# A change to a kernel

A Trainium2 kernel in raw Bass. Each change is traced through the code before it is run; then its result is given, and at the end why.

## The inputs

From the reference program:

~~~python
kernel_name = 'mk_adaln_d4_jaxref_r8_5e1dcc'
~~~

The reference program's inputs, by name, type and shape:

~~~text
L0_attn_hidden_states: float32 [4, 512, 256]
L0_attn_conv_w: float32 [8192, 1, 4]
L0_attn_w_qkv: float32 [256, 8192]
L0_attn_w_z: float32 [256, 4096]
L0_attn_w_b: float32 [256, 32]
L0_attn_w_a: float32 [256, 32]
L0_attn_w_out: float32 [4096, 256]
L0_attn_dt_bias: float32 [32]
L0_attn_A_log: float32 [32]
L0_attn_norm_w: float32 [128]
L0_ffn_gate_w: float32 [16, 256]
L0_ffn_w1: bfloat16 [16, 176, 256]
L0_ffn_w2: bfloat16 [16, 256, 176]
L0_ffn_w3: bfloat16 [16, 176, 256]
L0_ffn_sw1: bfloat16 [352, 256]
L0_ffn_sw2: bfloat16 [256, 352]
L0_ffn_sw3: bfloat16 [352, 256]
L0_c: float32 [4, 256]
L0_wmod: float32 [256, 1536]
L1_attn_wq: float32 [256, 3072]
L1_attn_wkv_a: float32 [256, 128]
L1_attn_kv_norm_w: float32 [64]
L1_attn_wkv_b: float32 [64, 4096]
L1_attn_wo: float32 [2048, 256]
L1_ffn_wq_gate: int32 [704, 256]
L1_ffn_s_gate: float32 [704]
L1_ffn_wq_up: int32 [704, 256]
L1_ffn_s_up: float32 [704]
L1_ffn_wq_down: int32 [256, 704]
L1_ffn_s_down: float32 [256]
L1_c: float32 [4, 256]
L1_wmod: float32 [256, 1536]
L2_attn_Wq_w: float32 [256, 256]
L2_attn_Wq_b: float32 [256]
L2_attn_Wo_w: float32 [256, 256]
L2_attn_Wo_b: float32 [256]
L2_attn_rms_w: float32 [256]
L2_ffn_select_weight: float32 [8, 256, 8]
L2_ffn_select_mean_diff: float32 [8, 256]
L2_ffn_imp_center: float32 [8]
L2_ffn_imp_slope: float32 [8]
L2_ffn_lora_update: float32 [8, 256, 8]
L2_ffn_lora_degen: float32 [8, 256, 8]
L2_ffn_bias_w: float32 [8, 256]
L2_ffn_debias_w: float32 [8, 256]
L2_c: float32 [4, 256]
L2_wmod: float32 [256, 1536]
L3_attn_Wq: float32 [256, 256]
L3_attn_Wk: float32 [256, 256]
L3_attn_Wv: float32 [256, 256]
L3_attn_Wo: float32 [256, 256]
L3_ffn_W1: float32 [1024, 256]
L3_ffn_W2: float32 [256, 1024]
L3_ffn_W3: float32 [1024, 256]
L3_c: float32 [4, 256]
L3_wmod: float32 [256, 1536]
~~~

## The kernel

This version passes the check below. Parts that the changes do not touch are left out, as marked.

~~~python
from contextlib import ExitStack
import numpy as np
import concourse.bass as bass
from concourse import mybir
ALU = mybir.AluOpType
ACT = mybir.ActivationFunctionType
AX_X = mybir.AxisListType.X
F32 = mybir.dt.float32
BF16 = mybir.dt.bfloat16
I32 = mybir.dt.int32
P = 128
NB, S, D = 4, 512, 256
# ... lines 13 to 15 left out
HALF = P // 2
# ... lines 17 to 37 left out
class Phase:
# ... lines 39 to 49 left out
    def clear(self):
        ids = sorted(s.num for s in self.sems)
        start = ids[0]
        for a, b in zip(ids, ids[1:] + [None]):
# ... lines 54 to 104 left out
def modulations(k, later):
    nc, d = k.nc, k.dram
    with Phase(nc, "mod") as ph:
# ... lines 108 to 121 left out
        with nc.Block() as block:
# ... lines 123 to 136 left out
            def _(act):
# ... lines 138 to 140 left out
                def broadcast(l):
                    for kk in range(KD):
                        for b in range(NB):
                            last = act.activation(cbc[:, l, kk, b, :], k.ones[:, :], ACT.Copy,
# ... lines 145 to 147 left out
                for l in range(LAYERS):
                    if l + 1 < LAYERS:
                        broadcast(l + 1)
                    for n in range(4):
                        act.wait_ge(gates, 4 * l + n + 1)
                        after(act, gates_kept, 4 * (l - 1) + n + 1)
                        act.activation(raw[:, n, :], k.bank[1 + n][:, :], ACT.Copy, scale=4.0).then_inc(raw_s, 1)
# ... lines 155 to 391 left out
HEADS = range(RPH)
# ... lines 393 to 402 left out
def delta_pipeline(k, ph, gates, rates):
# ... lines 404 to 426 left out
    kkm = sb("kkm", [P, NB, P])
# ... lines 428 to 431 left out
    inj, et, vs, ttb = per("inj"), per("et"), per("vs"), per("ttb")
# ... lines 433 to 435 left out
    c0, c_odd, c_even, off = small("c0"), small("c_odd"), small("c_even"), small("off")
    turn = [sb(f"turned{j}", [P, 4, NB, HALF]) for j in HEADS]
# ... lines 438 to 440 left out
    names = """ar_in t_flip t_vt t_ks t_z t_qs t_pu t_ku t_yt a_ct a_c a_inv a_t11 a_xs a_u12 a_vs a_zs a_ms a_yt
        v_et v_u v_t v_w v_t0 v_x0 v_u2 v_qs v_o v_y v_s v_y2 p_in p_nt p_pt p_sd""".split()
    hs = [{n: sem(f"{n}{j}") for n in names} for j in HEADS]
# ... lines 444 to 446 left out
    halves = (slice(0, HALF), slice(HALF, P))
    LO, HI = halves
    TS, CT, EYE = (3, 0, 2, 0, 2, 0), 1, 3
    MOVED = (slice(1, 4, 2), slice(0, 2), slice(1, 3), slice(0, 2))
    T_AT = (1, 0, 1, 0, 0)
    def power(i, j):
        return c0[j] if i == 0 else c_odd[j] if i % 2 else c_even[j]
    def target(j, p):
        return halves[p if j == 0 else 1 - p]
# ... lines 456 to 476 left out
    def pow_bank(j):
        return bank[S_BANK[j]][:, 0:NB * HALF].rearrange("p (b n) -> p b n", b=NB)
    def turn_bank(j):
        return bank[Q_BANK[j]][:, :].rearrange("p (b a n) -> p b a n", b=NB, a=2)
# ... lines 481 to 507 left out
        if m == 0:
            pe.wait_ge(s["v_cv"], count(q, V_ITEMS))
        elif m == 4:
            pe.wait_ge(s["a_sq"], turned(q, NC))
        else:
            pe.wait_ge(s["a_z"], 2 * NC * q + m)
        for i in range(2):
            for kk in range(KD):
                last = pe.matmul(bank[PJ_B][:, i * D:(i + 1) * D],
                                 k.hT[:, kk, 2 * (m % 2) + i, m // 2 * P:(m // 2 + 1) * P],
                                 wvz[:, kk, RPH * DH:], start=(kk == 0), stop=(kk == KD - 1))
        last.then_inc(s["t_zp"], 1)
    def turn_kq(pe, q, n):
        if n == 0:
            after(pe, s["a_z"], 2 * NC * q + 4)
            pe.wait_ge(s["a_si"], count(q, V_ITEMS + K_ITEMS))
        if n == NC:
            after(pe, s["a_z"], 2 * NC * q + 8)
            pe.wait_ge(s["a_si"], count(q, ITEMS))
        after(pe, s["a_sq"], turned(q, n) if n % NC or q < 0 else 0)
        f = key if n < NC else query
        each_turned(pe, PJ_B, lambda b: f((q + 1) % 2, n % NC, b)).then_inc(s["t_kq"], 1)
    def rec_free(pe, t, j):
        if t >= 0 and t % NC:
            pe.wait_ge(hs[j]["v_s"], open_chunks(t))
        elif t >= 0:
            pe.wait_ge(hs[j]["v_o"], carried(t))
    def kk_prod(pe, t):
        rec_free(pe, t, 0)
        par, c = next_par(t), next_chunk(t)
        each(pe, R_BANK[0], lambda b: key(par, c, b), lambda b: key(par, c, b)).then_inc(s["t_kk"], 1)
    def qk_prod(pe, t):
        rec_free(pe, t, 1)
        par, c = next_par(t), next_chunk(t)
        each(pe, R_BANK[1], lambda b: key(par, c, b), lambda b: query(par, c, b)).then_inc(s["t_qk"], 1)
    def flip(pe, t):
        for j in HEADS:
            after(pe, hs[j]["v_u"], t)
            after(pe, hs[j]["a_u12"], t)
            for b in range(NB):
                for p in halves:
                    last = pe.matmul(pow_bank(j)[p, b, :], c0[j][p, b, :], turn[j][p, EYE, b, :], start=True, stop=True)
            last.then_inc(hs[j]["t_flip"], 1)
    def next_power(pe, t, i):
        for j in HEADS:
            pe.wait_ge(hs[j]["a_ct"], 5 * t + i + 1)
            after(pe, hs[j]["a_c"], 4 * t + i if i else 0)
        for b in range(NB):
            for p in range(2):
                for j in HEADS:
                    last = pe.matmul(pow_bank(j)[target(j, p), b, :], turn[j][halves[p], CT, b, :], power(i, j)[halves[p], b, :],
                                     start=True, stop=True)
        last.then_inc(s["t_c"], 1)
    def next_turned(pe, t, i):
        for j in HEADS:
            if i:
                pe.wait_ge(hs[j]["v_t"], 5 * t + i)
            else:
                after(pe, hs[j]["a_xs"], t)
        for b in range(NB):
            for p in range(2):
                for j in HEADS:
                    if i < 4:
                        out, moved = turn_bank(j)[target(j, p), b, :, :], turn[j][halves[p], MOVED[i], b, :]
                    else:
                        out, moved = turn_bank(j)[target(j, p), b, T_AT[i], :], turn[j][halves[p], TS[i], b, :]
                    last = pe.matmul(out, power(i, j)[halves[p], b, :], moved, start=True, stop=True)
        last.then_inc(s["t_q"], 1)
    def inverse(pe, t):
        for j in HEADS:
# ... lines 578 to 586 stand in the diff
                for j in HEADS:
                    last = pe.matmul(pow_bank(j)[target(j, p), b, :], turn[j][halves[p], TS[5], b, :], c_odd[j][halves[p], b, :],
                                     start=True, stop=True)
        last.then_inc(s["t_inv"], 1)
    def corner_left(pe, t):
# ... lines 592 to 606 stand in the diff
        if c == 0:
            pe.wait_ge(s["a_si"], count(t // NC, V_ITEMS))
        after(pe, s["v_acc"], t)
        each_turned(pe, R_BANK[j], lambda b: vr[:, j, b, c * P:(c + 1) * P]).then_inc(hs[j]["t_vt"], 1)
    def ks(pe, t, j):
        par, c = rec_par(t), rec_chunk(t)
        pe.wait_ge(hs[j]["a_vs"], t + 1)
        after(pe, hs[j]["v_s"], open_chunks(t - 1))
        each(pe, R_BANK[j], lambda b: key(par, c, b), lambda b: St[j][:, b, :]).then_inc(hs[j]["t_ks"], 1)
    def z_prod(pe, t, j):
        h, c = hs[j], rec_chunk(t)
        if c:
            pe.wait_ge(h["v_x0"], carried(t))
        else:
            pe.wait_ge(h["a_vs"], t + 1)
        after(pe, h["a_u12"], t)
        src = x0[j] if c else vs[j]
        each(pe, R_BANK[j], lambda b: ttb[j][:, b, :], lambda b: src[:, b, :]).then_inc(h["t_z"], 1)
    def qs(pe, t, j):
        par, c = rec_par(t), rec_chunk(t)
        pe.wait_ge(hs[j]["a_zs"], t + 1)
        each(pe, R_BANK[j], lambda b: query(par, c, b), lambda b: St[j][:, b, :]).then_inc(hs[j]["t_qs"], 1)
    def pu(pe, t, j):
        h = hs[j]
        pe.wait_ge(h["a_zs"], t + 1)
        if rec_chunk(t):
            pe.wait_ge(h["v_qs"], carried(t))
        after(pe, h["p_pt"], t)
        each(pe, R_BANK[j], lambda b: pto[j][:, b, :], lambda b: zz[j][:, b, :]).then_inc(h["t_pu"], 1)
    def ku(pe, t, j):
        h, par, c = hs[j], rec_par(t), rec_chunk(t)
        pe.wait_ge(h["v_u2"], open_chunks(t))
        if c:
            pe.wait_ge(h["v_o"], carried(t))
        else:
            pe.wait_ge(h["v_y"], t + 1)
        each(pe, R_BANK[j], lambda b: kt[:, par, c, b, :], lambda b: x0[j][:, b, :]).then_inc(h["t_ku"], 1)
    def y_turn(pe, t, j, more=True):
        h = hs[j]
        pe.wait_ge(h["v_y2"], t + 1)
        if more:
            pe.wait_ge(s["a_qk"] if j else s["v_kk"], t + 1)
        each_turned(pe, R_BANK[j], lambda b: yy[j][:, b, :]).then_inc(h["t_yt"], 1)
    def w_out(pe, t, j):
        c = rec_chunk(t)
        for i in HEADS: pe.wait_ge(hs[i]["a_yt"], t + 1)
        if c == 0:
            pe.wait_ge(s["p_wb"], t // NC + 1)
        for b in range(NB):
            last = pe.matmul(bank[R_BANK[b // 2]][:, (b % 2) * D:(b % 2 + 1) * D], ww[j][:, b, :],
                             wob[:, j, b, :], start=(j == 0 and b % 2 == 0), stop=(j == RPH - 1 and b % 2 == 1),
                             skip_group_check=True)
        if j == RPH - 1:
            last.then_inc(s["t_wo"], 1)
    def tensor_stage(pe, t):
        q, a = t // NC, t % NC
        old = rec_chunk(t) > 0
        flip(pe, t)
        if a == 0: project(pe, q, 0)
        if a == 1: project_z(pe, q, 0)
        if a == 2: project(pe, q, 12)
        if a == 3: project_z(pe, q, 6)
        for j in HEADS: v_turn(pe, t, j)
        next_power(pe, t, 0)
        next_turned(pe, t, 0)
        if old:
            for j in HEADS: ks(pe, t, j)
        if a == 0: project(pe, q, 1)
        if a == 1: project(pe, q, 8)
        if a == 2: project(pe, q, 13)
# ... lines 677 to 702 left out
        if a == 3: turn_kq(pe, q, 6)
        next_power(pe, t, 4)
        next_turned(pe, t, 4)
        if a:
            for j in HEADS: ku(pe, t, j)
        if a == 0:
            project(pe, q, 5)
            project(pe, q, 6)
        if a == 1: project_z(pe, q, 3)
        if a == 2:
            turn_kq(pe, q, 2)
            turn_kq(pe, q, 3)
        if a == 3: turn_kq(pe, q, 7)
        inverse(pe, t)
        kk_prod(pe, t)
        qk_prod(pe, t)
        if a == 1: project(pe, q, 11)
        if a == 2: project_z(pe, q, 4)
        corner_left(pe, t)
        for j in HEADS: y_turn(pe, t, j)
        if a == 0: project(pe, q, 7)
        if a == 2: project_z(pe, q, 5)
        corner(pe, t)
        for j in HEADS: w_out(pe, t, j)
    def tap(act, q, n):
        N = count(q, n)
        act.wait_ge(s["t_pj"], N + 1)
        if n % NB == 0 and n < V_ITEMS:
            act.wait_ge(hs[n // NB]["t_vt"], NC * q + 1)
        if n == V_ITEMS and q >= 0:
            for j in HEADS: act.wait_ge(hs[j]["t_ks"], carried(NC * q))
        if n == V_ITEMS + K_ITEMS and q >= 0:
            for j in HEADS: act.wait_ge(hs[j]["t_qs"], carried(NC * q))
        act.activation(raw(q, n), pj_bank(n), ACT.Copy, scale=taps(n)[:, TAPS - 1:TAPS]).then_inc(s["a_pj"], 1)
    def silu(act, q, n):
        N = count(q, n)
        act.wait_ge(s["v_cv"], N + 1)
        act.activation(raw(q, n), raw(q, n), ACT.Silu).then_inc(s["a_si"], 1)
    def silu_z(act, q, m):
        act.wait_ge(s["t_zp"], 2 * NC * q + m + 1)
        for j in HEADS: after(act, hs[j]["v_y"], NC * q + m // 2)
        out = zs[:, m // 2 % 2, 2 * (m % 2):2 * (m % 2) + 2, :, :].rearrange("p b j n -> p (b j n)")
        act.activation(out, bank[PJ_B][:, :], ACT.Silu).then_inc(s["a_z"], 1)
    def squares(act, q, n):
        par, N = (q + 1) % 2, turned(q, n)
        act.wait_ge(s["t_kq"], N + 1)
        if n < NC - 1:
            act.activation(kt[:, par, n, :, :], b4(PJ_B), ACT.Copy)
        if q >= 0:
            act.wait_ge(s["t_wo"], NC * q + (2 if n < NC else 3))
        after(act, s["v_ss"], N - 1)
        act.activation(ww[n % 2][:, :, :], b4(PJ_B), ACT.Square).then_inc(s["a_sq"], 1)
    def v_scaled(act, t, j):
        h, par, c = hs[j], rec_par(t), rec_chunk(t)
        act.wait_ge(h["t_vt"], t + 1)
        if c == 0:
            after(act, s["p_vec"], t // NC)
        after(act, h["t_z"], t)
        after(act, h["v_x0"], carried(t - 1))
        for b in range(NB):
            last = act.activation(vs[j][:, b, :], bank[R_BANK[j]][:, b * P:(b + 1) * P], ACT.Copy,
                                  scale=vsc[:, par, c, b:b + 1])
        last.then_inc(h["a_vs"], 1)
    def turned_start(act, t, j):
        act.wait_ge(hs[j]["t_flip"], t + 1)
        act.activation(turn[j][:, CT, :, :], pow_bank(j), ACT.Copy).then_inc(hs[j]["a_ct"], 1)
    def keep_power(act, t, i, j):
        act.wait_ge(s["t_c"], 5 * t + i + 1)
        act.activation(power(i + 1, j)[:, :, :], pow_bank(j), ACT.Copy).then_inc(hs[j]["a_c"], 1)
    def keep_turned(act, t, i, j):
        act.wait_ge(s["t_q"], 5 * t + i + 1)
# ... lines 774 to 792 stand in the diff
        act.activation(qkm[:, :, :], b4(R_BANK[1]), ACT.Copy).then_inc(s["a_qk"], 1)
    def z_copy(act, t, j):
        h = hs[j]
        act.wait_ge(h["t_z"], t + 1)
        after(act, h["t_pu"], t)
        after(act, h["v_u2"], open_chunks(t - 1))
        act.activation(zz[j][:, :, :], b4(R_BANK[j]), ACT.Copy).then_inc(h["a_zs"], 1)
    def mean_sq(act, t, j):
        h = hs[j]
        act.wait_ge(h["v_y"], t + 1)
        after(act, s["p_rho"], t)
        for b in range(NB):
            last = act.activation(zz[j][:, b, :], yy[j][:, b, :], ACT.Square, accum_out=ms[:, j, b:b + 1])
        last.then_inc(h["a_ms"], 1)
    def y_copy(act, t, j):
        q, a = t // NC, t % NC
        act.wait_ge(hs[j]["t_yt"], t + 1)
        if a > 1:
            act.wait_ge(s["v_ss"], turned(q, NC if a == 2 else 2 * NC))
        act.activation(ww[j][:, :, :], b4(R_BANK[j]), ACT.Copy).then_inc(hs[j]["a_yt"], 1)
    def scalar_stage(act, t):
        q, a = t // NC, t % NC
        for j in HEADS: turned_start(act, t, j)
        for j in HEADS: v_scaled(act, t, j)
        if a == 0: tap(act, q, 0)
        if a == 1: silu_z(act, q, 0)
        if a == 2: tap(act, q, 12)
        if a == 3: silu_z(act, q, 6)
        for j in HEADS: keep_power(act, t, 0, j)
        for j in HEADS: keep_turned(act, t, 0, j)
        if a == 0: tap(act, q, 1)
        if a == 1: tap(act, q, 8)
        if a == 2: tap(act, q, 13)
        if a == 3: silu_z(act, q, 7)
        for j in HEADS: keep_power(act, t, 1, j)
        for j in HEADS: keep_turned(act, t, 1, j)
        for j in HEADS: z_copy(act, t, j)
        if a == 0:
            silu(act, q, 0)
            tap(act, q, 2)
        if a == 1: silu_z(act, q, 1)
        if a == 2:
            silu(act, q, 12)
            squares(act, q, 0)
        if a == 3: squares(act, q, 4)
        for j in HEADS: keep_power(act, t, 2, j)
        for j in HEADS: keep_turned(act, t, 2, j)
        if a == 0:
            silu(act, q, 1)
            tap(act, q, 3)
        if a == 1:
            silu(act, q, 8)
            tap(act, q, 9)
        if a == 2:
            silu(act, q, 13)
            tap(act, q, 14)
        if a == 3: squares(act, q, 5)
        for j in HEADS: keep_power(act, t, 3, j)
        for j in HEADS: keep_turned(act, t, 3, j)
        if a == 0:
            silu(act, q, 2)
            tap(act, q, 4)
        if a == 1:
            silu(act, q, 9)
            silu_z(act, q, 2)
            tap(act, q, 10)
        if a == 2:
            silu(act, q, 14)
            squares(act, q, 1)
            tap(act, q, 15)
# ... lines 863 to 931 left out
    def kk_mask(dve, t):
        dve.wait_ge(s["t_kk"], order(t) + 1)
        for j in HEADS: after(dve, hs[j]["p_nt"], t + 1)
        dve.tensor_tensor(kkm[:, :, :], b4(R_BANK[0]), mask_bc(k.neglt[:, :], NB), ALU.mult).then_inc(s["v_kk"], 1)
    def decay(dve, t, j):
# ... lines 937 to 939 left out
        after(dve, h["p_nt"], t + 1)
        after(dve, h["p_pt"], t + 1)
        dve.tensor_tensor_scan(et[j][:, :, :].rearrange("p b n -> p (b n)"), ar[j][:, :],
                               inj[j][:, :, :].rearrange("p b n -> p (b n)"), 0.0, ALU.mult, ALU.add)\
            .then_inc(h["v_et"], 1)
    def start_power(dve, t, j):
# ... lines 946 to 949 left out
        for half in halves:
            last = dve.tensor_tensor(c0[j][half, :, :], kkm[half, :, half], et[j][half, :, half], ALU.mult)
        last.then_inc(h["v_u"], 1)
    def grow(dve, t, i, j):
# ... lines 954 to 957 left out
        old, new, add = turn[j][:, TS[i], :, :], turn[j][:, TS[i + 1], :, :], turn_bank(j)[:, :, T_AT[i], :]
        if i == 0 or j == 0:
            last = dve.tensor_tensor(new, old, add, ALU.add)
        else:
            for p in range(2):
                last = dve.tensor_tensor(new[halves[1 - p]], old[halves[p]], add[halves[1 - p]], ALU.add)
        last.then_inc(h["v_t"], 1)
    def last_factor(dve, t, j):
        dve.wait_ge(s["t_c"], 5 * t + 5)
        dve.tensor_tensor(c_odd[j][:, :, :], pow_bank(j), turn[j][:, EYE, :, :], ALU.add).then_inc(hs[j]["v_w"], 1)
# ... lines 968 to 1017 left out
        for i in range(2):
            x = k.x[:, 2 * i:2 * i + 2, c, :]
            last = dve.tensor_tensor(x, x, bank[R_BANK[i]][:, :].rearrange("p (b n) -> p b n", b=2), ALU.add)
        last.then_inc(s["v_acc"], 1)
    def vector_stage(dve, t):
        q, a = t // NC, t % NC
        old = rec_chunk(t) > 0
        if a == 0: convolve(dve, q, 0)
        if a == 1: scaled_out(dve, q)
        if a == 2: convolve(dve, q, 12)
        for j in HEADS: grow(dve, t, 0, j)
        if old:
            for j in HEADS: rhs(dve, t, j)
        if a == 0: convolve(dve, q, 1)
        if a == 1: convolve(dve, q, 8)
        if a == 2: convolve(dve, q, 13)
        for j in HEADS: grow(dve, t, 1, j)
        if a == 0: convolve(dve, q, 2)
        if a:
            for j in HEADS: update(dve, t, j)
        for j in HEADS: grow(dve, t, 2, j)
        if a == 2: norms(dve, q, 0)
        if a == 3: norms(dve, q, 4)
        if old:
            for j in HEADS: q_state(dve, t, j)
        if a == 0: convolve(dve, q, 3)
        if a == 1: convolve(dve, q, 9)
        if a == 2: convolve(dve, q, 14)
        if a == 3: norms(dve, q, 5)
        for j in HEADS: grow(dve, t, 3, j)
        for j in HEADS: output(dve, t, j)
        if a == 2: norms(dve, q, 1)
        if a == 3: norms(dve, q, 6)
        for j in HEADS: last_factor(dve, t, j)
        for j in HEADS: grow(dve, t, 4, j)
        if a == 0: convolve(dve, q, 4)
        if a == 1: convolve(dve, q, 10)
        if a == 2: convolve(dve, q, 15)
        if a:
            for j in HEADS: state(dve, t, j)
        for j in HEADS: normed(dve, t, j)
        if a == 2:
            norms(dve, q, 2)
            norms(dve, q, 3)
            key_vectors(dve, q)
        if a == 3:
            norms(dve, q, 7)
            query_vectors(dve, q)
        if a == 0: convolve(dve, q, 5)
        for j in HEADS: decay(dve, t, j)
        kk_mask(dve, t)
        for j in HEADS: start_power(dve, t, j)
        if a == 0:
            convolve(dve, q, 6)
            convolve(dve, q, 7)
        if a == 1: convolve(dve, q, 11)
        collect(dve, t)
    def next_gates(pool, q, kh):
        par = (q + 1) % 2
        pool.tensor_copy(cg[:, par, :, :, :, :].rearrange("p j i c b -> p (j i c b)"),
                         gates[:, bass.ds(RPH * kh, RPH), :, :, :].rearrange("p j i c b -> p (j i c b)"))\
            .then_inc(s["p_cg"], 1)
    def injected(pool, t, j):
        after(pool, hs[j]["v_et"], t)
        if next_chunk(t) == 0:
            pool.wait_ge(s["v_vec"], 7 * (max(t // NC, 0) + 1))
        pool.tensor_tensor(inj[j][:, :, :], mask_bc(k.ident[:, :], NB), row_bc(R[:, next_par(t), j, next_chunk(t), :], P),
                           ALU.mult).then_inc(hs[j]["p_in"], 1)
    def off_diagonal(pool, t, j):
        h = hs[j]
# ... lines 1088 to 1094 stand in the diff
        after(pool, h["v_et"], t)
        pool.wait_ge(h["t_pu"], t + 1)
        pool.tensor_tensor(pto[j][:, :, :], qkm[:, :, :], et[j][:, :, :], ALU.mult).then_inc(h["p_pt"], 1)
    def faded(pool, t, j):
        h, par, c = hs[j], rec_par(t), rec_chunk(t)
        after(pool, h["v_s"], open_chunks(t - 1))
        pool.wait_ge(h["t_qs"], carried(t))
        pool.tensor_tensor(St[j][:, :, :], St[j][:, :, :], row_bc(cg[:, par, j, 4, c, :], P), ALU.mult)\
            .then_inc(h["p_sd"], 1)
    def rms(pool, t):
        par, c = rec_par(t), rec_chunk(t)
        for j in HEADS: pool.wait_ge(hs[j]["a_ms"], t + 1)
        if c == 0:
            after(pool, s["v_q"], 2 * (t // NC))
            after(pool, s["p_fh"], t // NC)
        for j in HEADS: after(pool, hs[j]["v_y2"], t)
        pool.tensor_tensor(rho[:, 0, :, :], ms[:, :, :], mask_bc(f2[:, par, c, :], RPH), ALU.mult).then_inc(s["p_r"], 1)
        pool.wait_ge(s["p_r"], 3 * t + 1)
        pool.tensor_scalar(rho[:, 0, :, :], rho[:, 0, :, :], 1.0e-6, None, ALU.add).then_inc(s["p_r"], 1)
        pool.wait_ge(s["p_r"], 3 * t + 2)
        pool.tensor_tensor(rho[:, 1, :, :].rearrange("p j b -> p (j b)"), rho[:, 0, :, :].rearrange("p j b -> p (j b)"),
                           k.nhalf[:, 0:RPH * NB], ALU.pow).then_inc(s["p_r"], 1)
        pool.wait_ge(s["p_r"], 3 * t + 3)
        pool.tensor_tensor(rho[:, 2, :, :], rho[:, 1, :, :], mask_bc(fh[:, par, c, :], RPH), ALU.mult).then_inc(s["p_rho"], 1)
    fl = lambda v: v.rearrange("p c b -> p (c b)")
    def value_scale(pool, q):
        par, n = (q + 1) % 2, max(q, 0)
        pool.wait_ge(s["v_sse"], 2 * n + 1)
        pool.tensor_tensor(fl(vsc[:, par, :, :]), fl(sse[:, par, 0, :, :]), k.phalf[:, :], ALU.pow).then_inc(s["p_vec"], 1)
    def query_scale(pool, q):
        par, n = (q + 1) % 2, max(q, 0)
        pool.wait_ge(s["v_sse"], 2 * n + 2)
        pool.tensor_tensor(fl(fh[:, par, :, :]), fl(sse[:, par, 1, :, :]), k.nhalf[:, 0:NB * NC], ALU.pow)\
            .then_inc(s["p_fs"], 1)
        pool.wait_ge(s["p_fs"], n + 1)
        pool.tensor_scalar(fl(fh[:, par, :, :]), fl(fh[:, par, :, :]), DH ** -0.5, None, ALU.mult)\
            .then_inc(s["p_fh"], 1)
    def gated_out(pool, q):
        pool.wait_ge(s["v_wo"], q + 1)
        pool.wait_ge(s["t_wo"], NC * q + 1)
        for j in HEADS:
            last = pool.tensor_tensor(wob[:, j, :, :], mask_bc(wo[:, j, :], NB), k.gate[:, 0, :, :], ALU.mult)
        last.then_inc(s["p_wb"], 1)
    def pool_stage(pool, t, kh):
        q, a = t // NC, t % NC
        inner = 0 < rec_chunk(t) < NC - 1
        if a == 1: gated_out(pool, q)
        if a == 2: next_gates(pool, q, kh + q + 1)
        for j in HEADS: injected(pool, t, j)
        if a == 3: value_scale(pool, q)
        for j in HEADS: off_diagonal(pool, t, j)
        if inner:
            for j in HEADS: faded(pool, t, j)
        for j in HEADS: scores(pool, t, j)
        rms(pool, t)
        if a == 3: query_scale(pool, q)
    zeroed = (*ttb, *pto, *x0, *zz, *ww, *yy, *vs, *St, *et, zs, wob, vsc, fh, f2, nG, cg, rec, vr)
    with nc.Block() as block:
        @block.sync
        def _(sp):
            sp.dma_start(wkq[:, :, :], d["L0_wkq"][0]).then_inc(s["kq_in"], 16)
            sp.dma_start(ckq[:, :, :], d["L0_ckq"][0]).then_inc(s["kq_in"], 16)
            sp.dma_start(wvz[:, :, :], d["L0_wvz"][0]).then_inc(s["vz_in"], 16)
            sp.dma_start(cv[:, :, :], d["L0_cv"][0]).then_inc(s["vz_in"], 16)
            sp.dma_start(nw[:, :], d["L0_attn_norm_w"].unsqueeze(1)).then_inc(s["vz_in"], 16)
            for j in HEADS:
                sp.dma_start(turn[j][:, EYE, :, :], d["idstack"]).then_inc(s["vz_in"], 16)
            for j in HEADS:
                sp.dma_start(ar[j][:, :], rates[0, j, 0].partition_broadcast(P)).then_inc(hs[j]["ar_in"], 16)
            sp.wait_ge(s["t_pj"], K_ITEMS + Q_ITEMS)
            sp.wait_ge(s["v_cv"], K_ITEMS + Q_ITEMS)
            sp.dma_start(wkq[:, :, :], d["L0_wkq"][1]).then_inc(s["kq_in"], 16)
            sp.dma_start(ckq[:, :, :], d["L0_ckq"][1]).then_inc(s["kq_in"], 16)
            sp.wait_ge(s["vz_in"], 16 * 5)
            sp.wait_ge(s["kq_in"], 16 * 4)
            for j in HEADS: sp.wait_ge(hs[j]["ar_in"], 16)
        @block.tensor
        def _(pe):
            pe.wait_ge(s["kq_in"], 32)
            for n in range(V_ITEMS, ITEMS):
                project(pe, -1, n)
            for n in range(2 * NC):
                turn_kq(pe, -1, n)
            kk_prod(pe, -1)
            qk_prod(pe, -1)
        @block.scalar
        def _(act):
            act.wait_ge(s["kq_in"], 32)
            for n in range(V_ITEMS, ITEMS):
                tap(act, -1, n)
                silu(act, -1, n)
            act.wait_ge(s["init_s"], len(zeroed))
            for n in range(2 * NC):
                squares(act, -1, n)
            qk_copy(act, -1)
        @block.vector
        def _(dve):
            for n in range(V_ITEMS, ITEMS):
                convolve(dve, -1, n)
            for n in range(2 * NC):
                norms(dve, -1, n)
            dve.wait_ge(s["init_s"], len(zeroed))
            key_vectors(dve, -1)
            query_vectors(dve, -1)
            for j in HEADS: decay(dve, -1, j)
            kk_mask(dve, -1)
            for j in HEADS: start_power(dve, -1, j)
        @block.gpsimd
        def _(pool):
            for v in zeroed:
                pool.memset(v[tuple([slice(None)] * len(v.shape))], 0.0).then_inc(s["init_s"], 1)
            pool.memset(kq[:, 1, :, :, S - P:], 0.0)
            pool.memset(gates[:, KH * RPH:, :, :, :], 0.0)
            pool.wait_ge(s["init_s"], len(zeroed))
            next_gates(pool, -1, 0)
            for j in HEADS: injected(pool, -1, j)
            value_scale(pool, -1)
            query_scale(pool, -1)
    ph.clear()
    with nc.Fori(0, KH - ROUND + 1, ROUND) as kh:
        with nc.Block() as block:
            @block.sync
            def _(sp):
                for t in range(STAGES):
# ... lines 1219 to 1345 left out
def expert_mlp(k, tag, tiles, up, shares, w2):
    nc = k.nc
    LAG = 2
    with Phase(nc, tag) as ph:
# ... lines 1350 to 1361 left out
        with nc.Block() as block:
# ... lines 1363 to 1385 left out
            def _(act):
                def high(n):
                    act.wait_ge(hid_s, n + 1)
                    after(act, down_s, n - LAG)
                    act.activation(slot(n)[:, 0, :], hid[:, n % 2, :], ACT.Copy).then_inc(high_s, 1)
                def middle(n):
                    act.wait_ge(rest_s, n + 1)
                    act.activation(slot(n)[:, 1, :], rest[:, n % 2, :], ACT.Copy).then_inc(mid_s, 1)
# ... lines 1394 to 1432 left out
def experts(k):
# ... lines 1434 to 1436 left out
    with Phase(nc, "moe") as ph:
# ... lines 1438 to 1440 left out
        hs = ph.sb("h_split", [P, 3, KD, NB, S], BF16)
        shT = ph.sb("sharesT", [P, NB, S], BF16)
        with Phase(nc, "route") as p2:
# ... lines 1444 to 1467 left out
            with nc.Block() as block:
# ... lines 1469 to 1486 left out
                def _(act):
# ... lines 1488 to 1490 left out
                    act.activation(idb[:, :], k.ident[:, :], ACT.Copy).then_inc(cst, 1)
                    for i in range(2):
                        act.activation(part(0, i), hv(i), ACT.Copy).then_inc(hi_s, 1)
                    for i in range(2):
                        act.wait_ge(r_s, i + 1)
                        act.activation(part(1, i), rest[:, 0, :, :], ACT.Copy).then_inc(mid_s, 1)
                    for i in range(2):
                        act.wait_ge(turned, i + 1)
                        act.activation(shT[:, 2 * i:2 * i + 2, :].rearrange("p b n -> p (b n)"), bankb(i), ACT.Copy)\
# ... lines 1500 to 1588 left out
def hadamard_mlp(k):
    nc, d = k.nc, k.dram
    with Phase(nc, "hmlp") as ph:
        w = ph.sb("w", [P, KD, 2, HID3])
        dw = ph.sb("dw", [P, NH3, D])
        with Phase(nc, "fwht") as p2:
# ... lines 1595 to 1602 left out
            with nc.Block() as block:
# ... lines 1604 to 1628 left out
                def _(act):
                    for i in range(NH3 // 2):
                        act.wait_ge(turned, i + 1)
                        act.activation(dw[:, 2 * i:2 * i + 2, :].rearrange("p m n -> p (m n)"), k.bank[i][:, :], ACT.Copy,
# ... lines 1633 to 1635 left out
def attend(k, tag, heads, group, qT, kT, values, oT, blocks=None):
    nc = k.nc
    with Phase(nc, tag) as ph:
# ... lines 1639 to 1660 left out
        with nc.Block() as block:
            @block.tensor
            def _(pe):
# ... lines 1664 to 1671 left out
                def turn(h, t):
# ... lines 1673 to 1678 left out
                def weigh_pair(h):
# ... lines 1680 to 1683 left out
                    for j in range(NC):
                        for i in (h, h + 1):
                            head = order[i]
                            at = head % group * own // wide * wide
                            heads_here = wide // own
                            last = pe.matmul(bank[6 + g % 2][at:at + wide, j * P:S], values(head, j, at, wide), pt[:, i % 4, j, j * P:S],
# ... lines 1690 to 1694 left out
                for h in range(heads + 3):
                    for t in range(NC + lead):
# ... lines 1697 to 1700 left out
                        if t >= lead and 1 <= h <= heads:
                            turn(h - 1, t - lead)
# ... lines 1703 to 1767 left out
            def _(act):
# ... lines 1769 to 1778 left out
                def keep(h, t):
# ... lines 1780 to 1782 left out
                    act.activation(pt[:, h % 4, 0:t + 1, t * P:(t + 1) * P],
                                   bank[4 + t % 2][:, 0:keys(t)].rearrange("p (j n) -> p j n", n=P), ACT.Copy).then_inc(kept, 1)
                for h in range(heads + 3):
# ... lines 1786 to 1790 left out
                    if h >= 3 and (h - 1) % group == 0:
                        g = (h - 1) // group - 1
                        act.wait_ge(summed, group // 2 * (g + 1))
                        act.activation(oT[:, g, :], bank[6 + g % 2][:, :], ACT.Copy).then_inc(out, 1)
# ... lines 1795 to 1823 left out
def latent_attention(k):
    nc, d = k.nc, k.dram
    HG = 2
    with Phase(nc, "mla") as ph:
# ... lines 1828 to 1834 left out
        with Phase(nc, "absorb") as p2:
# ... lines 1836 to 1846 left out
            with nc.Block() as block:
# ... lines 1848 to 1864 left out
                def _(act):
                    for i in range(4):
                        act.wait_ge(q_s, i + 1)
                        for kk in range(KD):
                            last = act.activation(wA[:, kk, 4 * i:4 * i + 4, 0:RANK],
                                                  k.bank[i][:, kk * 4 * RANK:(kk + 1) * 4 * RANK].rearrange("p (h n) -> p h n", h=4),
                                                  ACT.Copy)
                        last.then_inc(kept, 1)
                    for i in range(4):
                        act.wait_ge(v_s, i + 1)
                        act.activation(wvo[:, 2 * i:2 * i + 2, :].rearrange("p g n -> p (g n)"), k.bank[4 + i][:, :], ACT.Copy)\
# ... lines 1876 to 1895 left out
        with nc.Fori(0, NB) as b:
            with Phase(nc, "mla_prep") as p2:
                names = "ht kv raw sq sse rs nrm nw rot rots lat kt ktt vps qa qx qn qs qc qd".split()
                s = {n: p2.sem(n) for n in names}
                with nc.Block() as block:
# ... lines 1901 to 1927 left out
                    def _(act):
                        act.wait_ge(s["kv"], 1)
                        act.activation(raw[:, :, :].rearrange("p t n -> p (t n)"), k.bank[0][:, :], ACT.Copy).then_inc(s["raw"], 1)
# ... lines 1931 to 1935 left out
                        for h in range(H1):
                            act.wait_ge(s["qa"], h + 1)
                            act.activation(q[0:RANK, h, :], k.bank[2 + h % 4][0:RANK, :], ACT.Copy, scale=SC).then_inc(s["qn"], 1)
                        act.wait_ge(s["kt"], 1)
                        act.activation(kT[:, :], k.bank[1][:, :], ACT.Copy).then_inc(s["ktt"], 1)
                        act.wait_ge(s["lat"], 1)
                        for i in range(2):
                            act.activation(vp[:, i, :, i * RANK:(i + 1) * RANK], kv[:, :, 0:RANK], ACT.Copy).then_inc(s["vps"], 1)
# ... lines 1944 to 1985 left out
def head_values(act, vp, src, done):
    n = P // DK2
    for t in range(NC):
        for g in range(KD):
            dst = vp[:, t, g * n * P:g * n * P + n * (P + DK2)].rearrange("p (h n) -> p h n", h=n)[:, :, 0:DK2]
            last = act.activation(dst, src(t, g).rearrange("p (h n) -> p h n", h=n), ACT.Copy)
# ... lines 1992 to 1998 left out
def rotary_prep(k, w, keys, values):
    nc, d = k.nc, k.dram
    G = P // DK2
    with Phase(nc, "rot_prep") as ph:
# ... lines 2003 to 2016 left out
        with nc.Block() as block:
# ... lines 2018 to 2062 left out
            def _(act):
                for s in range(NB + 1):
                    if s < NB:
                        for i in range(2):
# ... lines 2067 to 2069 left out
                            act.activation(htok[:, s % 2, 2 * i:2 * i + 2, :].rearrange("p t d -> p (t d)"), bank[i][:, :],
                                           ACT.Copy).then_inc(tok, 1)
# ... lines 2072 to 2076 left out
                    if s > 0:
                        b = s - 1
                        for kk in range(KD):
                            act.wait_ge(xt, KD * b + kk + 1)
                            after(act, qp, 2 * KD * (b - 1))
                            act.activation(xnT[:, b % 2, kk, :], bank[2 + kk][:, :], ACT.Copy, scale=w["rms"][:, kk:kk + 1])\
# ... lines 2083 to 2089 left out
                        for i in range(2):
                            act.wait_ge(vt, 2 * b + i + 1)
                            act.activation(values[:, b, 2 * i:2 * i + 2, :, 0:DK2].rearrange("p t h n -> p (t h) n"),
                                           bank[2 + i][:, :].rearrange("p (h n) -> p h n", n=DK2), ACT.Copy).then_inc(vts, 1)
# ... lines 2094 to 2129 left out
def rotary_attend(k, w, keys, values):
    nc = k.nc
    with Phase(nc, "rot_att") as ph:
# ... lines 2133 to 2147 left out
        for G in range(NG + 4):
            if 1 <= G <= NG:
                users.append(("turn", G - 1))
# ... lines 2151 to 2159 left out
        def ring_free(pe, u):
# ... lines 2161 to 2164 left out
            if before[0] == "turn":
# ... lines 2166 to 2172 left out
        with nc.Block() as block:
            @block.tensor
            def _(pe):
                def scores(G, st):
                    for i in range(HPG):
                        after(pe, maxed, nth(G, st, i) - HPG)
                        at = 0
                        rows = keys[32 * i:32 * (i + 1), G, :]
                        for t in SCORE_TILES[st]:
                            pe.matmul(bank[i][:, at:at + (t + 1) * P], rows[:, t * P:(t + 1) * P], rows[:, 0:(t + 1) * P],
                                      start=(at == 0), stop=False, skip_group_check=True)
                            at += (t + 1) * P
                    for i in range(HPG):
                        at = 0
                        for t in SCORE_TILES[st]:
                            at += (t + 1) * P
                            last = pe.matmul(bank[i][:, at - P:at], k.ident_h[:, :], k.causal_h[:, :], start=False,
                                             stop=(t == SCORE_TILES[st][-1]), skip_group_check=True)
                        last.then_inc(scored, 1)
                def turn_max(G):
                    pe.wait_ge(maxed, nth(G, 2, HPG - 1))
                    ring_free(pe, ("turn", G))
                    for t in range(NC):
                        last = pe.transpose(ring(("turn", G))[:, t * P:(t + 1) * P], mx[:, G % 2, t, :], k.ident[:, :])
                    last.then_inc(turned, 1)
                def turned_scores(G, first):
                    pe.wait_ge(shifted, G + 1)
                    for n in range(first, first + RING):
# ... lines 2201 to 2203 left out
                        at = 0
                        r = slice(32 * i, 32 * (i + 1))
                        for j in TURNED_TILES[st]:
                            last = pe.matmul(ring(u)[:, at:at + (NC - j) * P], keys[r, G, j * P:(j + 1) * P],
                                             own[r, G % 2, j * P:S], start=(at == 0), stop=(j == TURNED_TILES[st][-1]),
                                             skip_group_check=True)
                            at += (NC - j) * P
# ... lines 2211 to 2268 left out
            def _(dve):
                def maximum(G, st):
                    for i in range(HPG):
                        dve.wait_ge(scored, nth(G, st, i))
                        after(dve, turned, G - 1)
                        at, col = 0, 32 * i + DK2
                        for t in SCORE_TILES[st]:
                            last = dve.tensor_reduce(mx[:, G % 2, t, col:col + 1], bank[i][:, at:at + (t + 1) * P], AX_X,
                                                     ALU.max, negate=True)
                            at += (t + 1) * P
                        last.then_inc(maxed, 1)
                def shift(G):
                    dve.wait_ge(turned, G + 1)
                    after(dve, scoredT, 3 * HPG * (G - 1))
                    dve.scalar_tensor_tensor(own[:, G % 2, :], keys[:, G, :], w["rows"][:, 0:1], ring(("turn", G))[:, :],
# ... lines 2284 to 2315 left out
            def _(act):
                def exponent(G, n):
# ... lines 2318 to 2320 left out
                    at, width = (0, 512, 1024)[st], (512, 512, 256)[st]
                    act.activation(e[:, G % 2 * HPG + i, at:at + width], ring(("exp", G, st, i))[:, 0:width], ACT.Exp,
                                   scale=DK2 ** -0.5).then_inc(expd, 1)
                def take(G):
                    act.wait_ge(weighed, G + 1)
                    after(act, back, G - 1)
                    act.activation(raw[:, G % 2, :], bank[7][:, :], ACT.Copy).then_inc(taken, 1)
                def keep_out(b):
                    after(act, projected, 2 * b)
                    for kk in range(KD):
                        act.wait_ge(turned_out, KD * b + kk + 1)
                        act.activation(oT[:, kk, :], ring(("kept", b, kk))[:, :], ACT.Copy).then_inc(kept, 1)
# ... lines 2333 to 2378 left out
def block_prepare(k, w, keys, queries, values):
    nc = k.nc
    with Phase(nc, "blk_prep") as ph:
        projected, evicted, vproj, vkept = (ph.sem(n) for n in ("projected", "evicted", "vproj", "vkept"))
        bank = k.bank
        with nc.Block() as block:
# ... lines 2385 to 2415 left out
            def _(act):
                for b in range(NB):
                    for i in range(2):
                        act.wait_ge(vproj, 2 * b + i + 1)
                        act.activation(values[:, b, 2 * i:2 * i + 2, :, :].rearrange("p t h n -> p (t h n)"), bank[i][:, :],
                                       ACT.Copy).then_inc(vkept, 1)
        ph.clear()
def block_attend(k, w, keys, queries, values):
# ... lines 2424 to 2426 left out
    with Phase(nc, "blk_att") as ph:
# ... lines 2428 to 2440 left out
        doing = {n: (lambda G, lag=lag: 0 <= G - lag < NG) for n, lag in
                 (("score", 0), ("turn", 1), ("first", 1), ("sum", 2), ("second", LAG), ("weigh", LAG + 1))}
        batch_out = lambda G: (G - LAG - 5) // HPG if G >= LAG + 5 and (G - LAG - 5) % HPG == 0 else None
        slots, users = {}, []
        for G in rounds:
            if doing["turn"](G):
                users.append(("turn", G - 1))
# ... lines 2448 to 2459 left out
        def ring_free(pe, u):
# ... lines 2461 to 2464 left out
            if before[0] == "turn":
# ... lines 2466 to 2472 left out
        with nc.Block() as block:
            @block.tensor
            def _(pe):
                def scores(G, st):
                    for i in range(HPG):
                        after(pe, maxed, nth(G, HPG * st + i) - HPG)
                        at = 0
                        r = slice(32 * i, 32 * (i + 1))
                        for t in SCORE_TILES[st]:
                            pe.matmul(bank[i][:, at:at + (t + 1) * P], queries[r, G, t * P:(t + 1) * P],
                                      keys[r, G, 0:(t + 1) * P], start=(at == 0), stop=False, skip_group_check=True)
                            at += (t + 1) * P
                    for i in range(HPG):
                        at = 0
                        for t in SCORE_TILES[st]:
                            at += (t + 1) * P
                            last = pe.matmul(bank[i][:, at - P:at], k.ident_h[:, :], k.blockneg_h[:, :], start=False,
                                             stop=(t == SCORE_TILES[st][-1]), skip_group_check=True)
                        last.then_inc(scored, 1)
                def turn_max(G):
                    pe.wait_ge(maxed, nth(G, 3 * HPG - 1))
                    ring_free(pe, ("turn", G))
                    for t in range(NC):
                        last = pe.transpose(ring(("turn", G))[:, t * P:(t + 1) * P], mx[:, G % 2, t, :], k.ident[:, :])
                    last.then_inc(turned, 1)
                def turned_scores(which, done, G, first):
                    for n in range(first, first + RING):
# ... lines 2500 to 2502 left out
                        at = 0
                        r = slice(32 * i, 32 * (i + 1))
                        for j in TURNED_TILES[st]:
                            last = pe.matmul(ring(u)[:, at:at + (NC - j) * P], keys[r, G, j * P:(j + 1) * P],
                                             queries[r, G, j * P:S], start=(at == 0), stop=(j == TURNED_TILES[st][-1]),
                                             skip_group_check=True)
                            at += (NC - j) * P
# ... lines 2510 to 2547 left out
                for G in rounds:
                    first, second = doing["first"](G), doing["second"](G)
                    if doing["turn"](G): turn_max(G - 1)
# ... lines 2551 to 2565 left out
            def _(dve):
                def maximum(G, st):
                    for i in range(HPG):
                        dve.wait_ge(scored, nth(G, HPG * st + i))
                        after(dve, turned, G - 1)
                        at, col = 0, 32 * i + DK2
                        for t in SCORE_TILES[st]:
                            blocks = (t + 1) * P // BLOCK
                            last = dve.tensor_reduce(mx[:, G % 2, t, col:col + blocks],
                                                     inner(bank[i][:, at:at + (t + 1) * P]), AX_X, ALU.max, negate=True)
                            at += (t + 1) * P
                        last.then_inc(maxed, 1)
                def shift(G):
                    dve.wait_ge(scored, 3 * HPG * (G + 1))
                    dve.tensor_tensor(queries[:, G, :], queries[:, G, :], w["seen"][:, :], ALU.add).then_inc(hidden, 1)
                    dve.wait_ge(hidden, G + 1)
                    dve.wait_ge(turned, G + 1)
                    dve.tensor_tensor(queries[:, G, :], queries[:, G, :], ring(("turn", G))[:, :], ALU.add).then_inc(shifted, 1)
# ... lines 2584 to 2605 left out
                for G in rounds:
                    if doing["turn"](G): shift(G - 1)
# ... lines 2608 to 2614 left out
            def _(act):
                def exponent(which, G, n):
                    first = which == "first"
                    st, i = divmod(n, HPG)
                    at, width = (0, 512, 1024)[st], (512, 512, 256)[st]
                    act.wait_ge(scored1 if first else scored2, nth(G, n))
                    after(act, summed if first else weighed, G)
                    act.activation((e if first else wt)[:, i, at:at + width], ring((which, G, n))[:, 0:width], ACT.Exp)\
                        .then_inc(expd1 if first else expd2, 1)
                def take(G):
                    act.wait_ge(summed, G + 1)
                    after(act, shared, G - HPG + 1)
                    act.activation(sums[:, G % HPG, :], bank[7][:, :], ACT.Copy).then_inc(taken, 1)
# ... lines 2628 to 2639 left out
            def _(pool):
                def clear_corners(t, done, upto, G, at, n):
                    for i in range(HPG):
                        pool.wait_ge(upto, nth(G, HPG * n + i))
                        ev = t[:, i, at:at + (1024 if n == 1 else 2 * P)].rearrange("p (a n) -> p a n", a=2)[:, :, 0:P]
# ... lines 2645 to 2676 left out
def low_rank_update(k):
    nc, d = k.nc, k.dram
    N, R = LN_N, LN_N * LN_S
    with Phase(nc, "lora") as ph:
# ... lines 2681 to 2723 left out
        with nc.Fori(0, NB) as b:
            with Phase(nc, "lora_run") as p2:
                s = {n: p2.sem(n) for n in names}
                pr_bank = k.bank[2][:, :].rearrange("p (t n) -> p t n", t=NC)
                with nc.Block() as block:
# ... lines 2729 to 2753 left out
                    def _(act):
                        for i in range(2):
                            act.wait_ge(s["tk"], i + 1)
                            act.activation(htok[:, 2 * i:2 * i + 2, :].rearrange("p t d -> p (t d)"), k.bank[i][:, :], ACT.Copy)\
# ... lines 2758 to 2769 left out
                        act.activation(bT[:, :, :].rearrange("p t n -> p (t n)"), k.bank[3][:, :], ACT.Copy).then_inc(s["btc"], 1)
# ... lines 2771 to 2967 left out
~~~

## The check

Each version is built for the chip and then run in the instruction-level simulator with its race detector on. The run must end, and the outputs must be finite and agree with the reference within bounds. A version can fail by a data race, a semaphore race, a deadlock, NaN or inf, wrong values, a read of memory that it has not written, or a refusal by the build. The simulator fills memory that was never written with NaN and refuses most reads of bytes that still belong to an earlier tile. The race detector takes semaphore waits and drains, with what follows from them, as order. Queue order serves between TensorE's matmuls and transposes, except in the row-tile case below; on another engine it does not order a compute instruction's write after an earlier compute instruction's read, whatever the distance. It also counts as data races, when nothing orders them, two engines on one PSUM bank and 32-partition quadrant, reads included; two matmuls from different row tiles of one tiling mode into one bank and quadrant; and two Pool instructions in which different Q7 cores both read or both write the same 16 partitions, the cores being counted from each operand's start partition. A wait on an engine's compute instruction covers its earlier compute instructions. Most reads of SBUF or PSUM bytes last written under another tensor's name are refused, padding included.

## Change 1, to the kernel above

~~~diff
--- before.py
+++ after.py
@@ -578,9 +578,8 @@
             pe.wait_ge(hs[j]["v_w"], t + 1)
             pe.wait_ge(hs[j]["v_t"], 5 * t + 5)
         for b in range(NB):
-            for j in HEADS:
-                at = halves[j]
-                last = pe.matmul(turn_bank(j)[LO, b, 0, :], c_odd[j][at, b, :], turn[j][at, TS[5], b, :], start=True, stop=True)
+            for at, j in zip(halves, HEADS):
+                last = pe.matmul(turn_bank(j)[at, b, 0, :], c_odd[j][at, b, :], turn[j][at, TS[5], b, :], start=True, stop=True)
         last.then_inc(s["t_t11"], 1)
         for b in range(NB):
             for p in range(2):
@@ -592,15 +591,19 @@
         for j in HEADS:
             pe.wait_ge(hs[j]["a_t11"], t + 1)
             pe.wait_ge(hs[j]["p_nt"], t + 1)
-            for b in range(NB):
-                last = pe.matmul(turn_bank(j)[HI, b, 0, :], off[j][LO, b, :], c_even[j][LO, b, :], start=True, stop=True)
+        for b in range(NB):
+            for j in HEADS:
+                last = pe.matmul(turn_bank(j)[halves[1 - j], b, 0, :], off[j][halves[j], b, :], c_even[j][halves[j], b, :],
+                                 start=True, stop=True)
         last.then_inc(s["t_xs"], 1)
     def corner(pe, t):
         for j in HEADS:
             pe.wait_ge(hs[j]["a_xs"], t + 1)
             pe.wait_ge(hs[j]["a_inv"], t + 1)
-            for b in range(NB):
-                last = pe.matmul(pow_bank(j)[LO, b, :], off[j][HI, b, :], ttb[j][HI, b, HI], start=True, stop=True)
+        for b in range(NB):
+            for j in HEADS:
+                moved = c_even[j][LO, b, :] if j else ttb[j][HI, b, HI]
+                last = pe.matmul(pow_bank(j)[halves[j], b, :], off[j][halves[1 - j], b, :], moved, start=True, stop=True)
         last.then_inc(s["t_u12"], 1)
     def v_turn(pe, t, j):
         c = rec_chunk(t)
@@ -774,19 +777,21 @@
         act.activation(turn[j][:, CT, :, :], turn_bank(j)[:, :, 1 - T_AT[i], :], ACT.Copy).then_inc(hs[j]["a_ct"], 1)
     def first_block(act, t, j):
         act.wait_ge(s["t_t11"], t + 1)
-        act.activation(c_even[j][LO, :, :], turn_bank(j)[LO, :, 0, :], ACT.Copy).then_inc(hs[j]["a_t11"], 1)
+        act.activation(c_even[j][halves[j], :, :], turn_bank(j)[halves[j], :, 0, :], ACT.Copy).then_inc(hs[j]["a_t11"], 1)
     def diagonal(act, t, j):
         act.wait_ge(s["t_inv"], t + 1)
         act.wait_ge(hs[j]["t_z"], t + 1)
         for half in halves:
             last = act.activation(ttb[j][half, :, half], pow_bank(j)[half, :, :], ACT.Copy)
+        if j:
+            last = act.activation(c_even[j][LO, :, :], pow_bank(j)[HI, :, :], ACT.Copy)
         last.then_inc(hs[j]["a_inv"], 1)
     def left_copy(act, t, j):
         act.wait_ge(s["t_xs"], t + 1)
-        act.activation(off[j][HI, :, :], turn_bank(j)[HI, :, 0, :], ACT.Copy).then_inc(hs[j]["a_xs"], 1)
+        act.activation(off[j][halves[1 - j], :, :], turn_bank(j)[halves[1 - j], :, 0, :], ACT.Copy).then_inc(hs[j]["a_xs"], 1)
     def corner_copy(act, t, j):
         act.wait_ge(s["t_u12"], t + 1)
-        act.activation(ttb[j][LO, :, HI], pow_bank(j)[LO, :, :], ACT.Copy).then_inc(hs[j]["a_u12"], 1)
+        act.activation(ttb[j][LO, :, HI], pow_bank(j)[halves[j], :, :], ACT.Copy).then_inc(hs[j]["a_u12"], 1)
     def qk_copy(act, t):
         act.wait_ge(s["t_qk"], order(t) + 1)
         for j in HEADS: after(act, hs[j]["p_pt"], t + 1)
@@ -1088,7 +1093,7 @@
         after(pool, h["v_et"], t)
         after(pool, s["v_kk"], t)
         after(pool, s["t_xs"], t)
-        pool.tensor_tensor(off[j][LO, :, :], kkm[LO, :, HI], et[j][LO, :, HI], ALU.mult).then_inc(h["p_nt"], 1)
+        pool.tensor_tensor(off[j][halves[j], :, :], kkm[LO, :, HI], et[j][LO, :, HI], ALU.mult).then_inc(h["p_nt"], 1)
     def scores(pool, t, j):
         h = hs[j]
         after(pool, s["a_qk"], t)
~~~

### Trace

1. The hunks, in order.
- H1 `inverse`: the t11 product of head j goes to `turn_bank(j)[halves[j], b, 0, :]` instead of `[LO]`. Operands are unchanged.
- H2 `corner_left`: all waits come first, then b outer and j inner. Output is `turn_bank(j)[halves[1-j]]`, operands `off[j][halves[j]]` and `c_even[j][halves[j]]`.
- H3 `corner`: same reordering. Output is `pow_bank(j)[halves[j]]`, stationary `off[j][halves[1-j]]`. Moved is `ttb[0][HI,b,HI]` for j=0 and `c_even[1][LO,b,:]` for j=1.
- H4 `first_block`: copies `halves[j]` to `halves[j]`.
- H5 `diagonal`: for j=1 a new ACT copy `c_even[1][LO] <- pow_bank(1)[HI]`, which now carries `a_inv`.
- H6 `left_copy`: uses `halves[1-j]` on both sides.
- H7 `corner_copy`: reads `pow_bank(j)[halves[j]]`, still writes `ttb[j][LO,:,HI]`.
- H8 Pool `off_diagonal`: writes `off[j][halves[j]]` from `kkm[LO,:,HI]` and `et[j][LO,:,HI]`.

2. Head 0. With `halves[0]=LO` and `halves[1]=HI`, every changed expression for j=0 equals the old one. Only the issue order changes. The new accesses all belong to head 1.

3. Values for head 1.
- t11 product, 64×64 per b, now lands in partitions 64–127 of `Q_BANK[1]`. `first_block` copies it to `c_even[1][HI]`.
- Pool puts N = `kkm[LO,:,HI]*et[1][LO,:,HI]` in `off[1][HI]`.
- `corner_left` computes `off[1][HI]^T @ c_even[1][HI]`, the same two matrices as before, into LO. `left_copy` moves it to `off[1][LO]`.
- `corner` computes `off[1][LO]^T @ c_even[1][LO]`. `c_even[1][LO]` is the copy of `pow_bank(1)[HI]`, the same source that `diagonal` writes to `ttb[1][HI,:,HI]`.
- The result goes to `pow_bank(1)[HI]`, and `corner_copy` moves it to `ttb[1][LO,:,HI]`.

The arithmetic matches the old chain, provided `small` and `per` tiles share a dtype; `small` is left out. Every matmul has `start=True`, so nothing accumulates on stale bits.

4. Row tiles and banks. In `corner_left` j=0 uses rows LO into `Q_BANK[0]` HI and j=1 uses rows HI into `Q_BANK[1]` LO: different banks. The earlier t11 writes were j=0 rows LO into `Q_BANK[0]` LO and j=1 rows HI into `Q_BANK[1]` HI.
- Can t11 for j=1 (rows HI, into HI) meet `next_turned(t,4)`, where p=0 has rows LO and `target(1,0)=HI` in the same bank? `inverse` waits `v_t >= 5t+5`; `grow(4)` reads that bank after the matmul (its waits are left out). This orders them.
- `corner` j=1 (rows LO into `S_BANK[1]` HI) follows the inverse matmuls, and waits `a_inv`, which follows `t_inv`.
- `flip(t+1)` writes `pow_bank(1)[HI]` from rows HI after `after(pe, a_u12, t+1)`, which follows `t_u12`.
- `next_turned(t+1,0)` waits `a_xs`, which follows `t_xs`.

No row-tile clash is open.

5. PSUM reads against PE writes for head 1.
- `first_block` reads `Q_BANK[1]` HI after `t_t11`; `corner_left` waits `a_t11` before writing that bank.
- `left_copy` reads LO after `t_xs`.
- `keep_turned(4)`, if it runs, read the whole bank. The t11 write only swaps which half it hits.
- The new copy in `diagonal` reads `pow_bank(1)[HI]` under `t_inv`, and `corner` overwrites it only after `a_inv`, which sits on that copy.

6. The new write to `c_even[1][LO]`. Earlier readers are PE `next_power`/`next_turned` with i=4 (`power(4,j)` is `c_even`), which precede `t_inv` in the PE queue, and `corner(t-1)`, likewise. `act.wait_ge(t_inv, t+1)` covers them. The next writer is `keep_power(t+1,1)`, waiting `t_c >= 5(t+1)+2`, a PE instruction after `corner(t)`. `first_block` writes the other half. `corner_left` reads only `c_even[1][HI]`, so there is no overlap.

7. Overwrites of `off[1]`.
- Pool writes `off[1][HI]` at stage t after `after(pool, t_xs, t)`. Its only reader is `corner_left`; the t-1 read is covered by `t_xs >= t`. `corner` reads `off[1][LO]`, not HI.
- ACT writes `off[1][LO]` after `t_xs >= t+1`, which comes after `corner(t-1)` on PE.

Run with t=0, 1 and the last stage, the counts are t, t+1 as in the old code. Each semaphore still receives one increment per stage per head.

8. Deadlock from hoisted waits. Before, PE waited for head 1's `a_t11`, `p_nt`, `a_xs`, `a_inv` after issuing head 0's matmuls, but the increments `t_xs` and `t_u12` came only after both heads. Nothing could depend on head 0's half alone, so moving the waits up adds no cycle.

9. H8 on Pool: inputs start at partition 0 and the output at partition 64 for j=1. The Trainium skill, "GPSIMD Engine Reference", states that core k owns partitions 16k..16k+15 and warns that consecutive Pool instructions are no barrier between cores. The check counts cores from each operand's start partition. So the write of `off[1][64:128]` is done by cores 0–3, while any Pool instruction whose output starts at partition 0 writes partitions 64–127 with cores 4–7.

10. Neighbours of `off_diagonal(t,1)` on Pool, from `pool_stage`:
- Before it: `gated_out` when a=1, `next_gates` when a=2, `injected(t,0)`, `injected(t,1)` writing `inj[j][:,:,:]` over 128 partitions, `value_scale` when a=3, and `off_diagonal(t,0)` on LO only.
- After it: `faded(t,j)` writing `St[j]` over 128 partitions, `scores` writing `pto[j]` over 128, then `rms`.

Different cores therefore write partitions 64–79, 80–95 and so on. The rule speaks of the same 16 partitions, not the same bytes. In the old code the output began at partition 0, so cores and partitions agreed; the change creates the mismatch.

11. Is `injected(t,1)` ordered before `off_diagonal(t,1)`? `decay(t,j)` reads `inj[j]` and increments `v_et`. The waits are `after(pool, v_et, t)` and `after(pool, v_kk, t)`. In the loop, value t is reached by `decay(t-1)` and `kk_mask(t-1)`, which follow `injected(t-1)`, not `injected(t)`. `t_xs >= t` comes from `corner_left(t-1)`, also earlier. No wait on `p_in` for stage t is printed, so the pair is unordered.

12. Is `scores(t,0)` ordered after `off_diagonal(t,1)`? It waits `a_qk >= t`, `v_et >= t`, `t_pu >= t+1`. `pu(t)` on PE precedes `corner_left(t)`, the first PE wait on `p_nt >= t+1`. `kk_mask(t)` and `decay(t)` wait on `p_nt`, but `scores` needs only their stage t-1 values. `a_qk >= t` is from the previous stage. No printed wait links them, so cores 4–7 write `pto[0][64:128]` while cores 0–3 may still write `off[1][64:128]`. This arises at t=0 on every schedule.

13. Legality. The skill's check on equal start partitions concerns the SBUF inputs, and both start at 0. Whether the build accepts a Pool output starting at a different partition from its inputs, the Trainium skill does not say. The ACT copies from HI to LO cross 64 partitions from PSUM, a form `grow` uses on DVE; this remains a lesser risk of refusal.

14. Weighing. Values, PSUM banks, row tiles and semaphore counts close. The open fault is the shifted Pool write of `off[1][HI]`, unordered against `injected(t,j)` and `scores(t,j)`, which write the same partitions from other Q7 cores. A build refusal would come earlier but rests on nothing printed. The forecast is a data race in the first loop stage.

Verdict before the run: it fails with a data race (chance of passing: 22 in 100).

### Result

The version failed with a data race.

~~~text
RaceCondition: Serialization hazard (Pool instruction with Q7 core 4 writing SBUF partitions 64-79 then Pool instruction with Q7 core 0 writing SBUF partitions 64-79): the earlier instruction is Pool instruction #44 and engine Pool is only synchronized with Pool instructions through #42 when the current instruction issues; two Q7 cores both reading, or both writing, the same 16 SBUF partitions at the same time can corrupt data and hang the Pool engine (seen on trn2 hardware). Make the Pool engine wait for the earlier instruction's completion before it issues the current one.
Earlier instruction:
I-11980 :  PL TensorTensor out=[dt.float32@dh_inj1_set:[[512, 128], [1, 512]]] in=[dt.float32@ident_set:[[128, 128], [0, 4], [1, 128]], dt.float32@dh_R_set+20:[[64, 128], [1, 4], [0, 128]]] op=AluOpType.mult  update:S[dh_p_in1]++1
Current instruction:
I-11982 :  PL TensorTensor out=[dt.float32@dh_off1_set+16384:[[256, 64], [1, 256]]] in=[dt.float32@dh_kkm_set+64:[[512, 64], [128, 4], [1, 64]], dt.float32@dh_et1_set+64:[[512, 64], [128, 4], [1, 64]]] op=AluOpType.mult  update:S[dh_p_nt1]++1
~~~

## Why change 1 failed

Another version passed the same check. Against the failing version:

~~~diff
--- before.py
+++ after.py
@@ -1093,6 +1093,8 @@
         after(pool, h["v_et"], t)
         after(pool, s["v_kk"], t)
         after(pool, s["t_xs"], t)
+        if j:
+            pool.wait_ge(hs[0]["p_nt"], t + 1)
         pool.tensor_tensor(off[j][halves[j], :, :], kkm[LO, :, HI], et[j][LO, :, HI], ALU.mult).then_inc(h["p_nt"], 1)
     def scores(pool, t, j):
         h = hs[j]
@@ -1148,6 +1150,7 @@
         for j in HEADS: injected(pool, t, j)
         if a == 3: value_scale(pool, q)
         for j in HEADS: off_diagonal(pool, t, j)
+        pool.wait_ge(hs[1]["p_nt"], t + 1)
         if inner:
             for j in HEADS: faded(pool, t, j)
         for j in HEADS: scores(pool, t, j)
~~~

The change makes `off_diagonal` write `off[j][halves[j], :, :]` from inputs on `LO`. For j=1 the output starts at partition 64 (`dh_off1_set+16384` = 64 × 256). By the check's rule, cores count from each operand's start partition, so core 0 writes partitions 64-79 in I-11982. Two instructions earlier, I-11980, `injected(pool, t, 1)`, wrote `inj[1]` over 128 partitions, core 4 taking 64-79. The waits `v_et`, `v_kk`, `t_xs` at value t do not reach stage t's `injected`; the message has Pool synchronized only through #42, and I-11980 is #44. The rule concerns shared partitions, not bytes. In the passing kernel the output was `off[j][LO]`, so among the printed instructions of `pool_stage` each 16-partition group had one writing core.

The repair adds two waits. `pool.wait_ge(hs[0]["p_nt"], t + 1)` waits for `off_diagonal(t,0)`, which covers the earlier `injected` instructions. `pool.wait_ge(hs[1]["p_nt"], t + 1)` holds `faded`, `scores` and `rms` until the shifted write completes. Both are real completion waits, so they cure the overlap.

The message says such pairs can corrupt data and hang the Pool engine, as seen on trn2 hardware. The Trainium skill, "GPSIMD Engine Reference", confirms that consecutive Pool instructions are no barrier between cores. Harm on a chip is likely, not run.

The trace in hindsight. Steps 9 and 11 decided it: the shifted write of `off[1][HI]` against `injected(t,1)`, the pair in the message. No step on the deciding path is found false. Step 13 misreads `grow`: its operand that crosses halves is `old`, in SBUF, while its PSUM operand `add` lies on the output's half, so it was no precedent for an ACT copy that crosses from PSUM. Step 7's last sentence is loose, since `t_t11`, `t_xs` and `t_u12` rise once per stage for both heads together. Step 5's `keep_turned` reads one slot of the bank, not all of it, and step 6 leaves out that `power(2, j)` is `c_even` too, so the i=2 products also read it, earlier in the PE queue.

Step 12's second fault, `scores(t,0)` after the shifted write, is absent from the passing version, which waits on `hs[1]["p_nt"]` before `faded` and `scores`; the message stops at the first pair, so that race alone is not run.

Settled: the build accepts the Pool output at partition 64 and the ACT copies between halves (step 13). The passing version bears out the values and PSUM ordering of steps 3 to 8 in the simulator. Steps 3 and 4 rested on left-out lines (`small`, the waits of `grow`), step 11 on the left-out `after` and the rest of `Phase.clear`, and step 12 on the left-out place of `pu` in `tensor_stage`.

To carry over. When a change gives a Pool operand a different start partition from the Pool instructions around it, work out which Q7 core touches each 16-partition group. Check for a completion wait both before and after that instruction, even where the tensors differ.
